# Normalised linear attention and top-one mixture-of-experts block with shared expert

A Trainium2 kernel in raw Bass, and a series of changes to it. Each change is traced through the code, then its result is given.

The kernel handles the tokens in chunks of four 128-row tiles. A step loop of `STEPS` iterations, unrolled in Python, runs on the scalar, vector, gpsimd and tensor engines and pipelines normalisation, projection, per-head attention products, a second normalisation and router logits over the chunks. Weights that need full precision from `F32R` matmuls are kept as a high and a low part in SBUF, and PSUM banks such as `ps_xT`, `ps_vk` and `setup_bank` are shared by successive uses. After the step loop, tokens are scattered into expert slots in DRAM, the experts and the shared network run in loops, and the results are gathered and added. Dependences between engines, and many within one engine, are carried by counting semaphores that are raised by finished instructions and awaited with `wait_ge`.

## The inputs

The reference program's inputs, by name, type and shape:

~~~text
L0_attn_x: float32 [4, 1024, 128]
L0_attn_Wq: float32 [128, 128]
L0_attn_bq: float32 [128]
L0_attn_Wk: float32 [128, 128]
L0_attn_bk: float32 [128]
L0_attn_Wv: float32 [128, 128]
L0_attn_bv: float32 [128]
L0_attn_Wo: float32 [128, 128]
L0_attn_bo: float32 [128]
L0_attn_m: float32 [16]
L0_ffn_router_w: float32 [16, 128]
L0_ffn_gate_up_proj: float32 [16, 128, 256]
L0_ffn_down_proj: float32 [16, 128, 128]
L0_ffn_shared_gate_w: float32 [512, 128]
L0_ffn_shared_up_w: float32 [512, 128]
L0_ffn_shared_down_w: float32 [128, 512]
~~~

## The kernel

This version passes the check below.

~~~python
from contextlib import ExitStack
import numpy as np
import concourse.bass as bass
from concourse import mybir
ALU = mybir.AluOpType
ACT = mybir.ActivationFunctionType
AX = mybir.AxisListType
F32 = mybir.dt.float32
F32R = mybir.dt.float32r
I32 = mybir.dt.int32
P = 128
def build_block(nc, x, Wq, bq, Wk, bk, Wv, bv, Wo, bo, m, router_w, gate_up, down, shared_gate, shared_up,
                shared_down, out):
    B, S, D = x.shape
    HEADS = m.shape[0]
    HD = D // HEADS
    E, _, F2 = gate_up.shape
    F = F2 // 2
    SF = shared_gate.shape[0]
    T = B * S
    NT = T // P
    TB = S // P
    Q = 4
    NQ = NT // Q
    QB = TB // Q
    KC = SF // P
    NG = -(-(NT + E - 1) // Q)
    SLOT_TILES = NG * Q
    SLOTS = SLOT_TILES * P
    QKV = 3 * D
    QRING = 2
    RING = 3
    EPS = 1e-5
    EC = 4
    C1 = 4
    assert D == P and F == P and QB == 2 and NG == 12 and KC == 4
    x_slots = nc.dram_tensor("x_slots", (SLOTS, D), F32, kind="Internal").ap()
    y_slots = nc.dram_tensor("y_slots", (SLOTS, D), F32, kind="Internal").ap()
    x_rows = x.rearrange("b (j p) d -> p (b j) d", p=P)
    out_rows = out.rearrange("b (j p) d -> p (b j) d", p=P)
    with ExitStack() as ctx:
        def sb(name, shape, dt=F32):
            return ctx.enter_context(nc.sbuf_tensor(name, shape, dt))
        def sem(name):
            return ctx.enter_context(nc.semaphore(name))
        xres = sb("xres", [P, NT, D])
        xn = sb("xn", [P, NT, D])
        hT = sb("hT", [P, 2, T], F32R)
        st1 = sb("st1", [P, NT, 6])
        mv1 = sb("mv1", [P, NT, 2])
        rs1 = sb("rs1", [P, NT])
        nm2 = sb("nm2", [P, NT])
        st2 = sb("st2", [P, NT, 6])
        mv2 = sb("mv2", [P, NT, 2])
        rs2 = sb("rs2", [P, NT])
        w_o = sb("w_o", [P, D])
        ident = sb("ident", [P, P])
        before = sb("before", [P, P])
        ones = sb("ones", [P, P])
        eps_col = sb("eps_col", [P, 1])
        zero_col = sb("zero_col", [P, 1])
        rwT = sb("rwT", [P, 2, E], F32R)
        sgT = sb("sgT", [P, 2, SF], F32R)
        suT = sb("suT", [P, 2, SF], F32R)
        sdT = sb("sdT", [P, 2, KC * D], F32R)
        w_gu = sb("w_gu", [P, 2, E, F2], F32R)
        w_dn = sb("w_dn", [P, E, D])
        top = sb("top", [P, NT])
        score = sb("score", [P, NT])
        cnt = sb("cnt", [P, E])
        tot_i = sb("tot_i", [P, E], I32)
        til_i = sb("til_i", [P, E], I32)
        til = sb("til", [P, E])
        til_end = sb("til_end", [P, E])
        base = sb("base", [P, E])
        pos_f = sb("pos_f", [P, NT])
        pos = sb("pos", [P, NT], I32)
        eid_f = sb("eid_f", [1, SLOT_TILES])
        eid = sb("eid", [1, SLOT_TILES], I32)
        rank_key = sb("rank_key", [P, NT, E])
        run_mask = sb("run_mask", [P, E, NT])
        tile_no = sb("tile_no", [1, SLOT_TILES, E])
        with ExitStack() as attention:
            def sb_a(name, shape, dt=F32):
                return attention.enter_context(nc.sbuf_tensor(name, shape, dt))
            w_raw = sb_a("w_raw", [P, 2, EC, F2])
            qkv = sb_a("qkv", [P, QRING, Q, QKV])
            sq = sb_a("sq", [P, Q, 2 * D])
            xT = sb_a("xT", [P, 2, Q * P])
            qT = sb_a("qT", [P, RING, Q * P])
            ss = sb_a("ss", [P, 2, Q, 2 * HEADS])
            rn = sb_a("rn", [P, 2, Q, 2 * HEADS])
            vkm = sb_a("vkm", [P, 2, D])
            wb = sb_a("wb", [P, 2, D])
            w_qkv = sb_a("w_qkv", [P, QKV])
            b_qkv = sb_a("b_qkv", [P, QKV])
            center = sb_a("center", [P, P])
            w_c = sb_a("w_c", [P, QKV])
            b_o = sb_a("b_o", [P, D])
            m_col = sb_a("m_col", [P, 1])
            m_tmp = sb_a("m_tmp", [P, 4])
            head_mask = sb_a("head_mask", [P, D])
            rw_in = sb_a("rw_in", [E, D])
            sg_in = sb_a("sg_in", [P, KC, D])
            su_in = sb_a("su_in", [P, KC, D])
            sd_in = sb_a("sd_in", [P, SF])
        sg_act = sb("sg_act", [P, 2, 512])
        s_act = sb("s_act", [P, 2, 512])
        s_spl = sb("s_spl", [P, 2, 2, 512], F32R)
        yT = sb("yT", [P, 512])
        xgT = sb("xgT", [P, 2, 2, Q * P], F32R)
        e_actT = sb("e_actT", [P, 2, Q * P])
        xg = sb("xg", [P, 2, Q, D])
        eg_act = sb("eg_act", [P, 2, Q, F])
        e_act = sb("e_act", [P, 2, Q, F])
        yg = sb("yg", [P, 2, Q, D])
        key = sb("key", [P, NT, E])
        ktop = sb("ktop", [P, NT])
        hot = sb("hot", [P, E, NT])
        run = sb("run", [P, E, NT])
        past = sb("past", [1, SLOT_TILES, E])
        bank = [ctx.enter_context(nc.psum_tensor(f"bank{i}", [P, 512], F32)) for i in range(4)]
        pair = ctx.enter_context(nc.psum_tensor("quad_banks", [P, 4, 512], F32))
        ps_xT, ps_qy, ps_vk, ps_log = bank
        ps_yT, ps_y = bank[0], bank[1]
        ps_gT, ps_aT, ps_yg = bank[0], bank[1], bank[2]
        setup_bank = bank[3]
        ld_x = [sem(f"ld_x{c}") for c in range(NQ)]
        ld_we = [sem(f"ld_we{n}") for n in range(E // EC)]
        ld_wd, ld_m = sem("ld_wd"), sem("ld_m")
        ld_wa, ld_ws = sem("ld_wa"), sem("ld_ws")
        we_hi, we_lo = sem("we_hi"), sem("we_lo")
        k_col, k_id, k_pool = sem("k_col"), sem("k_id"), sem("k_pool")
        z_done, zero_st = sem("z_done"), sem("zero_st")
        dch = sem("dch")
        ach = sem("ach")
        m_step = sem("m_step")
        var1, std1, rstd1 = sem("var1"), sem("std1"), sem("rstd1")
        center_rdy, wc_mm, wc_rdy, bo_add = sem("center_rdy"), sem("wc_mm"), sem("wc_rdy"), sem("bo_add")
        xT_mm, xT_sb = sem("xT_mm"), sem("xT_sb")
        qkv_mm, qkv_sb, sq_done, ss_done = sem("qkv_mm"), sem("qkv_sb"), sem("sq_done"), sem("ss_done")
        ssum, nrm, rn_rdy = sem("ssum"), sem("nrm"), sem("rn_rdy")
        v_rdy, q_rdy = sem("v_rdy"), sem("q_rdy")
        vk_mm, vkm_rdy, wb_mm, wb_rdy = sem("vk_mm"), sem("vkm_rdy"), sem("wb_mm"), sem("wb_rdy")
        qT_mm, qT_sb, y_mm, x1_rdy = sem("qT_mm"), sem("qT_sb"), sem("y_mm"), sem("x1_rdy")
        var2, std2, rstd2, h_rdy = sem("var2"), sem("std2"), sem("rstd2"), sem("h_rdy")
        su_mm, su_cp, su_lo, log_mm = sem("su_mm"), sem("su_cp"), sem("su_lo"), sem("log_mm")
        hT_rdy = sem("hT_rdy")
        top_rdy, score_rdy, hs_rdy, cnt_rdy, cnt_mm, pos_rdy, eid_rdy = (
            sem("top_rdy"), sem("score_rdy"), sem("hs_rdy"), sem("cnt_rdy"), sem("cnt_mm"), sem("pos_rdy"),
            sem("eid_rdy"))
        scat = sem("scat")
        s_gu_mm, s_silu, s_act_rdy, s_hi, s_spl_rdy, s_dn_mm = (
            sem("s_gu_mm"), sem("s_silu"), sem("s_act_rdy"), sem("s_hi"), sem("s_spl_rdy"), sem("s_dn_mm"))
        yT_sb, yT_mm, y_free = sem("yT_sb"), sem("yT_mm"), sem("y_free")
        xg_ld = [sem("xg_ld0"), sem("xg_ld1")]
        gT_mm, gT_sb, e_gu_mm, e_silu, e_act_rdy = (
            sem("gT_mm"), sem("gT_sb"), sem("e_gu_mm"), sem("e_silu"), sem("e_act_rdy"))
        gT_hi = sem("gT_hi")
        aT_mm, aT_sb, e_dn_mm, yg_rdy = sem("aT_mm"), sem("aT_sb"), sem("e_dn_mm"), sem("yg_rdy")
        yg_st = [sem("yg_st0"), sem("yg_st1")]
        gat = [sem(f"gat{c}") for c in range(NQ)]
        fin, out_st = sem("fin"), sem("out_st")
        block = ctx.enter_context(nc.Block())
        def tiles(c):
            return range(Q * c, Q * c + Q)
        STEPS = NQ + 4
        SPLIT_STEPS = (1, 3, 5, 7)
        def live(c):
            return 0 <= c < NQ
        turns = [("x", 0)] + [(kind, c) for s in range(STEPS) for kind, c in (("h", s - 4), ("x", s + 1)) if live(c)]
        turn_no = {turn: n + 1 for n, turn in enumerate(turns)}
        def slots(dram, g):
            return dram[bass.ds(g * (Q * P), Q * P), :].rearrange("(j p) d -> p j d", p=P)
        def gate_up_banks(par):
            return pair[:, 2 * par:2 * par + 2, :].rearrange("p a (b n) -> p (a b) n", b=2)
        def over_groups(step, eng):
            step(0, 0, (0,))
            step(0, 1, (1, 0))
            step(1, 0, (2, 1, 0))
            step(1, 1, (3, 2, 1, 0))
            step(2, 0)
            step(2, 1)
            with eng.Fori(3, NG // 2) as i:
                step(i, 0)
                step(i, 1)
            step(NG // 2, 0, (4, 3, 2, 1))
            step(NG // 2, 1, (4, 3, 2))
            step(NG // 2 + 1, 0, (4, 3))
            step(NG // 2 + 1, 1, (4,))
        @block.sync
        def _(sp):
            for c in range(NQ):
                sp.dma_start(xres[:, Q * c:Q * c + Q, :], x_rows[:, Q * c:Q * c + Q, :]).then_inc(ld_x[c], 16)
            sp.dma_start(sg_in[:], shared_gate.rearrange("(k f) h -> f k h", f=P)).then_inc(ld_ws, 16)
            sp.dma_start(su_in[:], shared_up.rearrange("(k f) h -> f k h", f=P)).then_inc(ld_ws, 16)
            sp.dma_start(sd_in[:], shared_down).then_inc(ld_ws, 16)
            sp.dma_start(rw_in[:], router_w).then_inc(ld_ws, 16)
            sp.wait_ge(z_done, 1)
            rows = x_slots.rearrange("(p r) d -> p (r d)", p=P)
            zeros = w_raw[:, 1].rearrange("p e n -> p (e n)")
            for i in range(SLOT_TILES * D // zeros.shape[1]):
                sp.dma_start(rows[:, i * zeros.shape[1]:(i + 1) * zeros.shape[1]], zeros).then_inc(zero_st, 16)
            for n in range(E // EC):
                if n == 1:
                    sp.wait_ge(zero_st, 16 * 6)
                if n >= 2:
                    sp.wait_ge(we_lo, n - 1)
                e = slice(n * EC, n * EC + EC)
                sp.dma_start(w_raw[:, n % 2], gate_up[e].rearrange("e h f -> h e f")).then_inc(ld_we[n], 16)
            sp.dma_start(w_dn[:], down.rearrange("e f h -> f e h")).then_inc(ld_wd, 16)
            def load_group(g, par):
                sp.dma_start(xg[:, par], slots(x_slots, g)).then_inc(xg_ld[par], 16)
            def experts(i, par, stages=(3, 2, 1, 0)):
                g = i * 2 + par
                if 0 in stages:
                    if not (isinstance(i, int) and g < 2):
                        sp.wait_ge(gT_mm, g - 1)
                    load_group(g, par)
            sp.wait_ge(scat, 16 * NT)
            over_groups(experts, sp)
            for c in range(NQ):
                sp.wait_ge(fin, c + 1)
                sp.dma_start(out_rows[:, Q * c:Q * c + Q, :], xn[:, Q * c:Q * c + Q, :]).then_inc(out_st, 16)
            sp.wait_ge(out_st, 16 * NQ)
        @block.gpsimd
        def _(pool):
            g = nc.gpsimd
            g.memset(eps_col[:], EPS)
            g.memset(zero_col[:], 0.0).then_inc(k_col, 1)
            g.memset(ident[:], 0.0)
            g.memset(before[:], 1.0)
            g.memset(ones[:], 1.0)
            g.memset(head_mask[:], 1.0)
            g.memset(run_mask[:], 1.0)
            g.memset(w_raw[:, 1], 0.0).then_inc(z_done, 1)
            pool.wait_ge(z_done, 1)
            g.affine_select(out=ident[:], in_=ident[:], compare_op=ALU.not_equal, fill=1.0, base=0,
                            pattern=[[-1, P]], channel_multiplier=1).then_inc(k_id, 1)
            g.affine_select(out=before[:], in_=before[:], compare_op=ALU.is_gt, fill=0.0, base=0,
                            pattern=[[1, P]], channel_multiplier=-1)
            g.affine_select(out=head_mask[:], in_=head_mask[:], compare_op=ALU.is_ge, fill=0.0, base=0,
                            pattern=[[-HD, HEADS], [0, HD]], channel_multiplier=1).then_inc(k_pool, 1)
            g.affine_select(out=run_mask[:], in_=run_mask[:], compare_op=ALU.not_equal, fill=0.0, base=0,
                            pattern=[[0, E], [1, NT]], channel_multiplier=0)
            g.iota(rank_key[:], pattern=[[0, NT], [-1, E]], base=E, channel_multiplier=0,
                   allow_small_or_imprecise_dtypes=True)
            g.iota(tile_no[:], pattern=[[1, SLOT_TILES], [0, E]], base=0, channel_multiplier=0,
                   allow_small_or_imprecise_dtypes=True)
            pool.wait_ge(k_pool, 1)
            g.affine_select(out=head_mask[:], in_=head_mask[:], compare_op=ALU.is_ge, fill=0.0, base=HD - 1,
                            pattern=[[HD, HEADS], [0, HD]], channel_multiplier=-1).then_inc(k_pool, 1)
            def scale_heads(c, col, r_col, done):
                pool.wait_ge(rn_rdy, c + 1)
                v = qkv[:, c % QRING, :, col:col + D].rearrange("p j (n d) -> p j n d", d=HD)
                r = rn[:, c % 2, :, r_col:r_col + HEADS].unsqueeze(3).broadcast_to([P, Q, HEADS, HD])
                g.tensor_tensor(v, v, r, ALU.mult).then_inc(done, 1)
            def add_bo(c):
                if c == 0:
                    pool.wait_ge(ld_wa, 16 * 8)
                pool.wait_ge(var1, c + 1)
                pool.wait_ge(xT_mm, turn_no["x", c])
                r = xres[:, Q * c:Q * c + Q, :]
                g.tensor_tensor(r, r, b_o[:].unsqueeze(1).broadcast_to([P, Q, D]), ALU.add).then_inc(bo_add, 1)
            def split_lo(n):
                e = slice(n * EC, n * EC + EC)
                pool.wait_ge(we_hi, n + 1)
                g.tensor_tensor(w_gu[:, 1, e, :], w_raw[:, n % 2], w_gu[:, 0, e, :].bitcast(F32), ALU.subtract
                                ).then_inc(we_lo, 1)
            for s in range(STEPS):
                if live(s - 1):
                    scale_heads(s - 1, 2 * D, HEADS, v_rdy)
                    scale_heads(s - 1, 0, 0, q_rdy)
                    add_bo(s - 1)
                if s in SPLIT_STEPS:
                    split_lo(SPLIT_STEPS.index(s))
            pool.wait_ge(zero_st, 16 * 6)
            pool.wait_ge(pos_rdy, 1)
            for t in range(NT):
                pool.wait_ge(hs_rdy, t + 1)
                g.indirect_dma_start(out=x_slots, out_offset=bass.IndirectOffsetOnAxis(ap=pos[:, t:t + 1], axis=0),
                                     in_=xn[:, t, :], in_offset=None).then_inc(scat, 16)
            for s in yg_st:
                pool.wait_ge(s, 16 * NG // 2)
            for t in range(NT):
                g.indirect_dma_start(out=xn[:, t, :], out_offset=None, in_=y_slots,
                                     in_offset=bass.IndirectOffsetOnAxis(ap=pos[:, t:t + 1], axis=0)
                                     ).then_inc(gat[t // Q], 16)
        @block.scalar
        def _(act):
            a = nc.scalar
            act.dma_start(m_col[:], m.unsqueeze(1).broadcast_to([HEADS, HD])).then_inc(ld_m, 16)
            for dst, src in ((w_qkv[:, 0:D], Wq), (w_qkv[:, D:2 * D], Wk), (w_qkv[:, 2 * D:QKV], Wv),
                             (b_qkv[:, 0:D], bq.partition_broadcast(P)), (b_qkv[:, D:2 * D], bk.partition_broadcast(P)),
                             (b_qkv[:, 2 * D:QKV], bv.partition_broadcast(P)),
                             (b_o[:], bo.partition_broadcast(P)), (w_o[:], Wo)):
                act.dma_start(dst, src).then_inc(ld_wa, 16)
            act.wait_ge(ld_m, 16)
            act.wait_ge(k_col, 1)
            a.activation(m_tmp[:, 0:1], m_col[:], ACT.Exp, bias=zero_col[:], scale=-1.0).then_inc(ach, 1)
            act.wait_ge(m_step, 1)
            a.activation(m_tmp[:, 3:4], m_tmp[:, 2:3], ACT.Exp, bias=zero_col[:],
                         scale=-float(np.log(S))).then_inc(ach, 1)
            def std(dst, mv, var, done, c):
                t = slice(Q * c, Q * c + Q)
                act.wait_ge(var, c + 1)
                a.activation(dst[:, t], mv[:, t, 1], ACT.Sqrt, bias=eps_col[:], scale=1.0).then_inc(done, 1)
            def norm_h(c):
                act.wait_ge(rstd2, c + 1)
                for t in tiles(c):
                    last = a.activation(xn[:, t, :], xres[:, t, :], ACT.Identity, bias=nm2[:, t:t + 1],
                                        scale=rs2[:, t:t + 1])
                last.then_inc(h_rdy, 1)
            def xT_copy(c):
                act.wait_ge(xT_mm, turn_no["x", c])
                if c >= 2:
                    act.wait_ge(qkv_mm, 2 * (c - 1))
                a.copy(xT[:, c % 2], ps_xT[:]).then_inc(xT_sb, 1)
            def hT_hi(c):
                act.wait_ge(xT_mm, turn_no["h", c])
                a.copy(hT[:, 0, 512 * c:512 * c + 512], ps_xT[:]).then_inc(xT_sb, 1)
            def square(c):
                act.wait_ge(qkv_sb, 2 * (c + 1))
                if c >= 1:
                    act.wait_ge(ss_done, c)
                a.activation(sq[:], qkv[:, c % QRING, :, 0:2 * D], ACT.Square).then_inc(sq_done, 1)
            def head_norms(c):
                act.wait_ge(ssum, c + 1)
                if c >= 2:
                    act.wait_ge(q_rdy, c - 1)
                a.activation(rn[:, c % 2], ss[:, c % 2], ACT.Sqrt).then_inc(nrm, 1)
            def qT_copy(c):
                act.wait_ge(qT_mm, c + 1)
                if c >= RING:
                    act.wait_ge(y_mm, c - RING + 1)
                a.copy(qT[:, c % RING], ps_qy[:]).then_inc(qT_sb, 1)
            def wb_copy(b):
                act.wait_ge(wb_mm, b + 1)
                if b >= 2:
                    act.wait_ge(y_mm, QB * (b - 1))
                a.copy(wb[:, b % 2], ps_vk[:, D:2 * D]).then_inc(wb_rdy, 1)
            def split_hi(n):
                act.wait_ge(ld_we[n], 16)
                a.copy(w_gu[:, 0, n * EC:n * EC + EC, :], w_raw[:, n % 2]).then_inc(we_hi, 1)
            def weights_hi(n):
                act.wait_ge(su_mm, n + 1)
                dst = (sgT, suT, sdT, rwT)[n][:, 0]
                a.copy(dst, setup_bank[:, 0:dst.shape[1]]).then_inc(su_cp, 1)
            act.wait_ge(wc_mm, 1)
            a.copy(w_c[:], pair[:, 0, 0:QKV]).then_inc(wc_rdy, 1)
            xT_copy(0)
            std(rs1, mv1, var1, std1, 0)
            for s in range(STEPS):
                if live(s - 1):
                    head_norms(s - 1)
                if live(s + 1):
                    std(rs1, mv1, var1, std1, s + 1)
                if live(s - 4):
                    hT_hi(s - 4)
                if 1 <= s < 5:
                    weights_hi(s - 1)
                if live(s - 3):
                    std(rs2, mv2, var2, std2, s - 3)
                if live(s + 1):
                    xT_copy(s + 1)
                if live(s - 3):
                    norm_h(s - 3)
                if live(s):
                    square(s)
                if live(s - 1):
                    qT_copy(s - 1)
                if live(s - 1) and (s - 1) % 2:
                    wb_copy((s - 1) // 2)
                if s in SPLIT_STEPS:
                    split_hi(SPLIT_STEPS.index(s))
            act.wait_ge(top_rdy, 1)
            a.activation(score[:], top[:], ACT.Sigmoid).then_inc(score_rdy, 1)
            act.wait_ge(score_rdy, 1)
            act.wait_ge(xT_mm, 2 * NQ)
            for t in range(NT):
                a.activation(xn[:, t, :], xn[:, t, :], ACT.Copy, scale=score[:, t:t + 1]).then_inc(hs_rdy, 1)
            def silu_shared(c, k):
                n = c * KC + k
                act.wait_ge(s_gu_mm, n + 1)
                a.activation(sg_act[:, k % 2], pair[:, 2 * (k % 2)], ACT.Silu).then_inc(s_silu, 1)
            def hi_shared(c, k):
                act.wait_ge(s_act_rdy, c * KC + k + 1)
                if not (isinstance(c, int) and c == 0 and k < 2):
                    act.wait_ge(s_dn_mm, c * KC + k - 1)
                a.copy(s_spl[:, k % 2, 0], s_act[:, k % 2]).then_inc(s_hi, 1)
            def yT_copy(c):
                act.wait_ge(s_dn_mm, (c + 1) * KC)
                a.copy(yT[:], ps_yT[:]).then_inc(yT_sb, 1)
            def shared(lo, hi):
                silu_shared(lo, 0)
                for k in range(1, KC):
                    silu_shared(lo, k)
                    hi_shared(lo, k - 1)
                with act.Fori(lo + 1, hi) as c:
                    silu_shared(c, 0)
                    hi_shared(c - 1, KC - 1)
                    silu_shared(c, 1)
                    hi_shared(c, 0)
                    yT_copy(c - 1)
                    for k in range(2, KC):
                        silu_shared(c, k)
                        hi_shared(c, k - 1)
                hi_shared(hi - 1, KC - 1)
                yT_copy(hi - 1)
            def experts(i, par, stages=(4, 3, 2, 1, 0)):
                g = i * 2 + par
                if 4 in stages:
                    act.wait_ge(yg_rdy, g - 3)
                    act.dma_start(slots(y_slots, g - 4), yg[:, par]).then_inc(yg_st[par], 16)
                if 3 in stages:
                    act.wait_ge(e_dn_mm, g - 2)
                    if not (isinstance(i, int) and g < 5):
                        act.wait_ge(yg_st[(par - 5) % 2], (i + (par - 5) // 2 + 1) * 16)
                    a.copy(yg[:, (par - 3) % 2].rearrange("p j d -> p (j d)"), ps_yg[:]).then_inc(yg_rdy, 1)
                if 1 in stages:
                    act.wait_ge(e_gu_mm, g)
                    a.activation(eg_act[:, (par - 1) % 2], gate_up_banks((par - 1) % 2)[:, :, 0:F],
                                 ACT.Silu).then_inc(e_silu, 1)
                if 0 in stages:
                    act.wait_ge(gT_mm, g + 1)
                    a.copy(xgT[:, par, 0], ps_gT[:]).then_inc(gT_hi, 1)
            shared(0, C1)
            over_groups(experts, act)
            shared(C1, NQ)
        @block.vector
        def _(dve):
            v = nc.vector
            links = [0]
            def link(ins):
                links[0] += 1
                ins.then_inc(dch, 1)
                dve.wait_ge(dch, links[0])
            def stats(c, st, mv, done):
                for t in tiles(c):
                    last = v.bn_stats(st[:, t, :], xres[:, t, :])
                link(last)
                for t in tiles(c):
                    last = v.bn_aggr(mv[:, t, :], st[:, t, :])
                last.then_inc(done, 1)
            def x_stats(c):
                dve.wait_ge(ld_x[c], 16)
                stats(c, st1, mv1, var1)
            def x_scales(c):
                t = slice(Q * c, Q * c + Q)
                dve.wait_ge(std1, c + 1)
                v.reciprocal(rs1[:, t], rs1[:, t]).then_inc(rstd1, 1)
            def h_scales(c):
                t = slice(Q * c, Q * c + Q)
                dve.wait_ge(std2, c + 1)
                link(v.reciprocal(rs2[:, t], rs2[:, t]))
                v.scalar_tensor_tensor(out=nm2[:, t], in0=mv2[:, t, 0], scalar=-1.0, in1=rs2[:, t], op0=ALU.mult,
                                       op1=ALU.mult).then_inc(rstd2, 1)
            def take_qkv(c):
                dve.wait_ge(rstd1, c + 1)
                if c >= QRING:
                    dve.wait_ge(qT_mm, c - QRING + 1)
                    dve.wait_ge(vk_mm, c - QRING + 1)
                for j, t in enumerate(tiles(c)):
                    if j % 2 == 0:
                        dve.wait_ge(qkv_mm, 2 * c + j // 2 + 1)
                    last = v.scalar_tensor_tensor(out=qkv[:, c % QRING, j, :], in0=pair[:, j, 0:QKV],
                                                  scalar=rs1[:, t:t + 1], in1=b_qkv[:], op0=ALU.mult, op1=ALU.add)
                    if j % 2:
                        last.then_inc(qkv_sb, 1)
            def head_sums(c):
                dve.wait_ge(sq_done, c + 1)
                if c >= 2:
                    dve.wait_ge(nrm, c - 1)
                v.tensor_reduce(ss[:, c % 2], sq[:].rearrange("p j (n d) -> p j n d", d=HD), AX.X, ALU.add
                                ).then_inc(ss_done, 1)
                dve.wait_ge(ss_done, c + 1)
                v.tensor_scalar(ss[:, c % 2], ss[:, c % 2], 1e-24, None, ALU.max).then_inc(ssum, 1)
            def inv_norms(c):
                dve.wait_ge(nrm, c + 1)
                v.reciprocal(rn[:, c % 2], rn[:, c % 2]).then_inc(rn_rdy, 1)
            def mask_vk(b):
                dve.wait_ge(vk_mm, QB * (b + 1))
                if b >= 2:
                    dve.wait_ge(wb_mm, b - 1)
                v.tensor_tensor(vkm[:, b % 2], ps_vk[:, 0:D], head_mask[:], ALU.mult).then_inc(vkm_rdy, 1)
            def add_attn(c):
                dve.wait_ge(y_mm, c + 1)
                dve.wait_ge(bo_add, c + 1)
                r = xres[:, Q * c:Q * c + Q, :]
                v.tensor_tensor(r, ps_qy[:].rearrange("p (j d) -> p j d", d=D), r, ALU.add).then_inc(x1_rdy, 1)
                dve.wait_ge(x1_rdy, c + 1)
                stats(c, st2, mv2, var2)
            def weights_lo(n):
                dve.wait_ge(su_cp, n + 1)
                w = (sgT, suT, sdT, rwT)[n]
                v.tensor_tensor(w[:, 1], setup_bank[:, 0:w.shape[2]], w[:, 0].bitcast(F32), ALU.subtract
                                ).then_inc(su_lo, 1)
            def hT_lo(c):
                dve.wait_ge(xT_sb, turn_no["h", c])
                v.tensor_tensor(hT[:, 1, 512 * c:512 * c + 512], ps_xT[:], hT[:, 0, 512 * c:512 * c + 512].bitcast(F32),
                                ALU.subtract).then_inc(hT_rdy, 1)
            dve.wait_ge(k_id, 1)
            v.tensor_scalar(center[:], ident[:], -1.0 / D, None, ALU.add).then_inc(center_rdy, 1)
            dve.wait_ge(ach, 1)
            link(v.tensor_scalar(m_tmp[:, 1:2], m_tmp[:, 0:1], 1.0, None, ALU.add))
            v.reciprocal(m_tmp[:, 2:3], m_tmp[:, 1:2]).then_inc(m_step, 1)
            dve.wait_ge(ach, 2)
            dve.wait_ge(k_pool, 2)
            link(v.tensor_scalar(head_mask[:], head_mask[:], m_tmp[:, 3:4], None, ALU.mult))
            x_stats(0)
            x_scales(0)
            x_stats(1)
            for s in range(STEPS):
                if live(s - 1):
                    head_sums(s - 1)
                if live(s + 2):
                    x_stats(s + 2)
                if live(s - 1):
                    inv_norms(s - 1)
                if live(s):
                    take_qkv(s)
                if live(s - 4):
                    hT_lo(s - 4)
                if live(s - 3):
                    add_attn(s - 3)
                if 1 <= s < 5:
                    weights_lo(s - 1)
                if live(s + 1):
                    x_scales(s + 1)
                if live(s - 3):
                    h_scales(s - 3)
                if live(s - 1) and (s - 1) % 2:
                    mask_vk((s - 1) // 2)
            v.engine_nop().then_inc(y_free, 1)
            dve.wait_ge(log_mm, NQ)
            dve.wait_ge(k_pool, 2)
            logits = ps_log[:].rearrange("p (t e) -> p t e", e=E)
            v.tensor_reduce(top[:], logits, AX.X, ALU.max).then_inc(top_rdy, 1)
            dve.wait_ge(top_rdy, 1)
            link(v.tensor_tensor(key[:], logits, top[:].unsqueeze(2).broadcast_to([P, NT, E]), ALU.is_equal))
            link(v.tensor_tensor(key[:], key[:], rank_key[:], ALU.mult))
            link(v.tensor_reduce(ktop[:], key[:], AX.X, ALU.max))
            link(v.tensor_tensor(hot[:].rearrange("p e t -> p t e"), key[:],
                                 ktop[:].unsqueeze(2).broadcast_to([P, NT, E]), ALU.is_equal))
            v.tensor_reduce(cnt[:], hot[:], AX.X, ALU.add).then_inc(cnt_rdy, 1)
            link(v.tensor_tensor_scan(run[:].rearrange("p e t -> p (e t)"), run_mask[:].rearrange("p e t -> p (e t)"),
                                      hot[:].rearrange("p e t -> p (e t)"), 0.0, ALU.mult, ALU.add))
            dve.wait_ge(cnt_mm, 1)
            link(v.tensor_scalar(tot_i[:], ps_vk[:, 32:32 + E], float(P - 1), None, ALU.add))
            link(v.tensor_scalar(til_i[:], tot_i[:], P.bit_length() - 1, None, ALU.logical_shift_right))
            link(v.tensor_copy(til[:], til_i[:]))
            link(v.tensor_tensor_scan(til_end[:], ones[:, 0:E], til[:], 0.0, ALU.mult, ALU.add))
            link(v.tensor_tensor(base[:], til_end[:], til[:], ALU.subtract))
            link(v.tensor_scalar(base[:], base[:], float(P), -1.0, ALU.mult, ALU.add))
            link(v.tensor_tensor(base[:], ps_vk[:, 0:E], base[:], ALU.add))
            link(v.tensor_tensor(run[:], run[:], base[:].unsqueeze(2).broadcast_to([P, E, NT]), ALU.add))
            link(v.tensor_tensor(run[:], run[:], hot[:], ALU.mult))
            link(v.tensor_reduce(pos_f[:], run[:].rearrange("p e t -> p t e"), AX.X, ALU.add))
            v.tensor_copy(pos[:], pos_f[:]).then_inc(pos_rdy, 1)
            link(v.tensor_tensor(past[:], til_end[0:1, :].unsqueeze(1).broadcast_to([1, SLOT_TILES, E]), tile_no[:],
                                 ALU.is_le))
            link(v.tensor_reduce(eid_f[:], past[:], AX.X, ALU.add))
            v.tensor_scalar(eid[:], eid_f[:], float(E - 1), float(D), ALU.min, ALU.mult).then_inc(eid_rdy, 1)
            def act_shared(c, k):
                dve.wait_ge(s_silu, c * KC + k + 1)
                if not (isinstance(c, int) and c == 0 and k < 2):
                    dve.wait_ge(s_spl_rdy, c * KC + k - 1)
                v.tensor_tensor(s_act[:, k % 2], pair[:, 2 * (k % 2) + 1], sg_act[:, k % 2], ALU.mult
                                ).then_inc(s_act_rdy, 1)
            def lo_shared(c, k):
                dve.wait_ge(s_hi, c * KC + k + 1)
                v.tensor_tensor(s_spl[:, k % 2, 1], s_act[:, k % 2], s_spl[:, k % 2, 0].bitcast(F32), ALU.subtract
                                ).then_inc(s_spl_rdy, 1)
            def add_shared(c):
                dve.wait_ge(yT_mm, c + 1)
                r = xres[:, bass.ds(c * Q, Q), :]
                v.tensor_tensor(r, ps_y[:].rearrange("p (j d) -> p j d", d=D), r, ALU.add).then_inc(y_free, 1)
            def shared(lo, hi):
                act_shared(lo, 0)
                for k in range(1, KC):
                    act_shared(lo, k)
                    lo_shared(lo, k - 1)
                with dve.Fori(lo + 1, hi) as c:
                    act_shared(c, 0)
                    lo_shared(c - 1, KC - 1)
                    act_shared(c, 1)
                    lo_shared(c, 0)
                    act_shared(c, 2)
                    lo_shared(c, 1)
                    add_shared(c - 1)
                    act_shared(c, 3)
                    lo_shared(c, 2)
                lo_shared(hi - 1, KC - 1)
                add_shared(hi - 1)
            def experts(i, par, stages=(3, 2, 1, 0)):
                g = i * 2 + par
                if 2 in stages:
                    dve.wait_ge(aT_mm, g - 1)
                    v.tensor_copy(e_actT[:, par], ps_aT[:]).then_inc(aT_sb, 1)
                if 1 in stages:
                    dve.wait_ge(e_silu, g)
                    v.tensor_tensor(e_act[:, (par - 1) % 2], gate_up_banks((par - 1) % 2)[:, :, F:F2],
                                    eg_act[:, (par - 1) % 2], ALU.mult).then_inc(e_act_rdy, 1)
                if 0 in stages:
                    dve.wait_ge(gT_hi, g + 1)
                    v.tensor_tensor(xgT[:, par, 1], ps_gT[:], xgT[:, par, 0].bitcast(F32), ALU.subtract
                                    ).then_inc(gT_sb, 1)
            shared(0, C1)
            over_groups(experts, dve)
            shared(C1, NQ)
            for c in range(NQ):
                dve.wait_ge(gat[c], 16 * Q)
                dve.wait_ge(y_free, NQ + 1)
                r = xn[:, Q * c:Q * c + Q, :]
                v.tensor_tensor(r, r, xres[:, Q * c:Q * c + Q, :], ALU.add).then_inc(fin, 1)
        @block.tensor
        def _(pe):
            te = nc.tensor
            pe.wait_ge(k_id, 1)
            def center_weights():
                pe.wait_ge(center_rdy, 1)
                pe.wait_ge(ld_wa, 16 * 8)
                te.matmul(pair[:, 0, 0:QKV], center[:], w_qkv[:], start=True, stop=True).then_inc(wc_mm, 1)
            def turn(src, kind, c):
                n = turn_no[kind, c]
                if kind == "x":
                    pe.wait_ge(ld_x[c], 16)
                else:
                    pe.wait_ge(h_rdy, c + 1)
                if n > 1:
                    pe.wait_ge(xT_sb, n - 1)
                    h_before = sum(k == "h" for k, _ in turns[:n - 1])
                    if h_before:
                        pe.wait_ge(hT_rdy, h_before)
                for j, t in enumerate(tiles(c)):
                    last = te.transpose(ps_xT[:, P * j:P * j + P], src[:, t, :], ident[:])
                last.then_inc(xT_mm, 1)
            def project(c):
                if c == 0:
                    pe.wait_ge(wc_rdy, 1)
                pe.wait_ge(xT_sb, turn_no["x", c])
                for j in range(Q):
                    if j % 2 == 0 and c >= 1:
                        pe.wait_ge(qkv_sb, 2 * (c - 1) + j // 2 + 1)
                    last = te.matmul(pair[:, j, 0:QKV], xT[:, c % 2, P * j:P * j + P], w_c[:], start=True, stop=True)
                    if j % 2:
                        last.then_inc(qkv_mm, 1)
            def v_by_k(c):
                b, h = divmod(c, QB)
                if h == 0 and b >= 1:
                    pe.wait_ge(wb_rdy, b)
                pe.wait_ge(v_rdy, c + 1)
                for j in range(Q):
                    last = te.matmul(ps_vk[:, 0:D], qkv[:, c % QRING, j, 2 * D:QKV], qkv[:, c % QRING, j, D:2 * D],
                                     start=(h == 0 and j == 0), stop=(h == QB - 1 and j == Q - 1))
                last.then_inc(vk_mm, 1)
            def fold_wo(b):
                pe.wait_ge(vkm_rdy, b + 1)
                te.matmul(ps_vk[:, D:2 * D], vkm[:, b % 2], w_o[:], start=True, stop=True).then_inc(wb_mm, 1)
            def turn_q(c):
                pe.wait_ge(q_rdy, c + 1)
                if c >= 2:
                    pe.wait_ge(x1_rdy, c - 1)
                if c >= 1:
                    pe.wait_ge(qT_sb, c)
                for j in range(Q):
                    last = te.transpose(ps_qy[:, P * j:P * j + P], qkv[:, c % QRING, j, 0:D], ident[:])
                last.then_inc(qT_mm, 1)
            def attend(c):
                pe.wait_ge(qT_sb, min(c + 2, NQ))
                pe.wait_ge(wb_rdy, c // QB + 1)
                if c >= 1:
                    pe.wait_ge(x1_rdy, c)
                for j in range(Q):
                    last = te.matmul(ps_qy[:, P * j:P * j + P], qT[:, c % RING, P * j:P * j + P], wb[:, c // QB % 2],
                                     start=True, stop=True)
                last.then_inc(y_mm, 1)
            def split_product(out, lhs, rhs):
                te.matmul(out, lhs[:, 0], rhs[:, 0], start=True, stop=False)
                te.matmul(out, lhs[:, 0], rhs[:, 1], start=False, stop=False)
                return te.matmul(out, lhs[:, 1], rhs[:, 0], start=False, stop=True)
            def route(c):
                pe.wait_ge(hT_rdy, c + 1)
                for t in tiles(c):
                    last = split_product(ps_log[:, E * t:E * t + E], hT[:, :, P * t:P * t + P], rwT)
                last.then_inc(log_mm, 1)
            def turn_weights(n):
                if n == 0:
                    pe.wait_ge(ld_ws, 16 * 4)
                else:
                    pe.wait_ge(su_lo, n)
                if n == 3:
                    last = te.transpose(setup_bank[:, 0:E], rw_in[:], ident[0:E, 0:E])
                else:
                    for k in range(KC):
                        src = (sg_in[:, k, :], su_in[:, k, :], sd_in[:, P * k:P * k + P])[n]
                        last = te.transpose(setup_bank[:, P * k:P * k + P], src, ident[:])
                last.then_inc(su_mm, 1)
            turn(xres, "x", 0)
            center_weights()
            for s in range(STEPS):
                if live(s):
                    project(s)
                if live(s - 4):
                    turn(xn, "h", s - 4)
                if live(s - 3):
                    attend(s - 3)
                if live(s + 1):
                    turn(xres, "x", s + 1)
                if s < 4:
                    turn_weights(s)
                if live(s - 4):
                    if s == 4:
                        pe.wait_ge(su_lo, 4)
                    route(s - 4)
                if live(s - 1):
                    v_by_k(s - 1)
                    turn_q(s - 1)
                    if (s - 1) % 2:
                        fold_wo((s - 1) // 2)
            pe.wait_ge(cnt_rdy, 1)
            te.matmul(ps_vk[:, 0:E], before[:], cnt[:], start=True, stop=True)
            te.matmul(ps_vk[:, 32:32 + E], ones[:], cnt[:], start=True, stop=True).then_inc(cnt_mm, 1)
            def gate_up_shared(c, k, first=False):
                n = c * KC + k
                if not (first and k < 2):
                    pe.wait_ge(s_act_rdy, n - 1)
                h = hT[:, :, bass.ds(c * 512, 512)]
                split_product(pair[:, 2 * (k % 2)], sgT[:, :, P * k:P * k + P], h)
                split_product(pair[:, 2 * (k % 2) + 1], suT[:, :, P * k:P * k + P], h).then_inc(s_gu_mm, 1)
            def down_shared(c, k):
                pe.wait_ge(s_spl_rdy, c * KC + k + 1)
                if k == 0 and not (isinstance(c, int) and c == 0):
                    pe.wait_ge(yT_sb, c)
                w, h = sdT[:, :, D * k:D * k + D], s_spl[:, k % 2]
                te.matmul(ps_yT[:], w[:, 0], h[:, 0], start=(k == 0), stop=False)
                te.matmul(ps_yT[:], w[:, 1], h[:, 0], start=False, stop=False)
                te.matmul(ps_yT[:], w[:, 0], h[:, 1], start=False, stop=(k == KC - 1)).then_inc(s_dn_mm, 1)
            def turn_y(c, first=False):
                pe.wait_ge(yT_sb, c + 1)
                pe.wait_ge(y_free, c + 1)
                for j in range(Q):
                    last = te.transpose(ps_y[:, P * j:P * j + P], yT[:, P * j:P * j + P], ident[:])
                last.then_inc(yT_mm, 1)
            def shared(lo, hi):
                gate_up_shared(lo, 0, lo == 0)
                gate_up_shared(lo, 1, lo == 0)
                for k in range(2, KC):
                    gate_up_shared(lo, k)
                    down_shared(lo, k - 2)
                with pe.Fori(lo + 1, hi) as c:
                    gate_up_shared(c, 0)
                    down_shared(c - 1, KC - 2)
                    gate_up_shared(c, 1)
                    down_shared(c - 1, KC - 1)
                    gate_up_shared(c, 2)
                    turn_y(c - 1)
                    down_shared(c, 0)
                    gate_up_shared(c, 3)
                    down_shared(c, 1)
                down_shared(hi - 1, KC - 2)
                down_shared(hi - 1, KC - 1)
                turn_y(hi - 1)
            def columns(g):
                _, vals = nc.values_load_multi_w_load_instructions(
                    eid[0:1, bass.ds(g * Q, Q)], engines=(mybir.EngineType.PE,), min_val=0, max_val=(E - 1) * D)
                return vals
            gu_cols = w_gu[:].rearrange("p s e c -> p s (e c)")
            dn_cols = w_dn[:].rearrange("p e c -> p (e c)")
            def experts(i, par, stages=(3, 2, 1, 0)):
                g = i * 2 + par
                if 3 in stages:
                    cols = columns(g - 3)
                    pe.wait_ge(aT_sb, g - 2)
                    if not (isinstance(g, int) and g == 3):
                        pe.wait_ge(yg_rdy, g - 3)
                    for j in range(Q):
                        mm = te.matmul(ps_yg[:, P * j:P * j + P], e_actT[:, (par - 3) % 2, P * j:P * j + P],
                                       dn_cols[:, bass.ds(cols[j], D)], start=True, stop=True)
                    mm.then_inc(e_dn_mm, 1)
                if 2 in stages:
                    pe.wait_ge(e_act_rdy, g - 1)
                    if not (isinstance(g, int) and g == 2):
                        pe.wait_ge(aT_sb, g - 2)
                    for j in range(Q):
                        mm = te.transpose(ps_aT[:, P * j:P * j + P], e_act[:, par, j, :], ident[:])
                    mm.then_inc(aT_mm, 1)
                if 1 in stages:
                    cols = columns(g - 1)
                    pe.wait_ge(gT_sb, g)
                    for j in range(Q):
                        mm = split_product(gate_up_banks((par - 1) % 2)[:, j, :],
                                           xgT[:, (par - 1) % 2, :, P * j:P * j + P],
                                           gu_cols[:, :, bass.ds(cols[j] * 2, F2)])
                    mm.then_inc(e_gu_mm, 1)
                if 0 in stages:
                    pe.wait_ge(xg_ld[par], (i + 1) * 16)
                    if not (isinstance(g, int) and g == 0):
                        pe.wait_ge(gT_sb, g)
                    for j in range(Q):
                        mm = te.transpose(ps_gT[:, P * j:P * j + P], xg[:, par, j, :], ident[:])
                    mm.then_inc(gT_mm, 1)
            shared(0, C1)
            pe.wait_ge(eid_rdy, 1)
            pe.wait_ge(we_lo, E // EC)
            pe.wait_ge(ld_wd, 16)
            over_groups(experts, pe)
            shared(C1, NQ)
_INS = ["L0_attn_x", "L0_attn_Wq", "L0_attn_bq", "L0_attn_Wk", "L0_attn_bk", "L0_attn_Wv", "L0_attn_bv", "L0_attn_Wo",
        "L0_attn_bo", "L0_attn_m", "L0_ffn_router_w", "L0_ffn_gate_up_proj", "L0_ffn_down_proj",
        "L0_ffn_shared_gate_w", "L0_ffn_shared_up_w", "L0_ffn_shared_down_w"]
def kernel(**inputs):
    import concourse.bacc as bacc
    from concourse.bass_utils import run_bass_kernel_spmd
    nc = bacc.Bacc("TRN2", target_bir_lowering=False, num_devices=1)
    arrays = {name: np.ascontiguousarray(inputs[name]) for name in _INS}
    args = [nc.dram_tensor(name, a.shape, F32, kind="ExternalInput").ap() for name, a in arrays.items()]
    out = nc.dram_tensor("out", arrays["L0_attn_x"].shape, F32, kind="ExternalOutput").ap()
    build_block(nc, *args, out)
    return run_bass_kernel_spmd(nc, [arrays], core_ids=[0]).results[0]["out"]
~~~

## The check

Each version is built for the chip and then run in the instruction-level simulator with its race detector on. The run must end, and the outputs must be finite and agree with the reference within bounds. A version can fail by a data race (a PSUM bank conflict among them), a semaphore race, a deadlock, NaN or inf, wrong values, a read of memory that it has not written, or a refusal by the build. The simulator fills memory that was never written with NaN and refuses most reads of bytes that still belong to an earlier tile.

## Change 1, to the kernel above

~~~diff
--- before.py
+++ after.py
@@ -87,6 +87,7 @@
             qkv = sb_a("qkv", [P, QRING, Q, QKV])
             sq = sb_a("sq", [P, Q, 2 * D])
             xT = sb_a("xT", [P, 2, Q * P])
+            hT_raw = sb_a("hT_raw", [P, 2, Q * P])
             qT = sb_a("qT", [P, RING, Q * P])
             ss = sb_a("ss", [P, 2, Q, 2 * HEADS])
             rn = sb_a("rn", [P, 2, Q, 2 * HEADS])
@@ -145,7 +146,7 @@
         qT_mm, qT_sb, y_mm, x1_rdy = sem("qT_mm"), sem("qT_sb"), sem("y_mm"), sem("x1_rdy")
         var2, std2, rstd2, h_rdy = sem("var2"), sem("std2"), sem("rstd2"), sem("h_rdy")
         su_mm, su_cp, su_lo, log_mm = sem("su_mm"), sem("su_cp"), sem("su_lo"), sem("log_mm")
-        hT_rdy = sem("hT_rdy")
+        hT_hi_rdy, hT_rdy = sem("hT_hi_rdy"), sem("hT_rdy")
         top_rdy, score_rdy, hs_rdy, cnt_rdy, cnt_mm, pos_rdy, eid_rdy = (
             sem("top_rdy"), sem("score_rdy"), sem("hs_rdy"), sem("cnt_rdy"), sem("cnt_mm"), sem("pos_rdy"),
             sem("eid_rdy"))
@@ -262,6 +263,10 @@
                 pool.wait_ge(xT_mm, turn_no["x", c])
                 r = xres[:, Q * c:Q * c + Q, :]
                 g.tensor_tensor(r, r, b_o[:].unsqueeze(1).broadcast_to([P, Q, D]), ALU.add).then_inc(bo_add, 1)
+            def hT_lo(c):
+                pool.wait_ge(hT_hi_rdy, c + 1)
+                g.tensor_tensor(hT[:, 1, 512 * c:512 * c + 512], hT_raw[:, c % 2],
+                                hT[:, 0, 512 * c:512 * c + 512].bitcast(F32), ALU.subtract).then_inc(hT_rdy, 1)
             def split_lo(n):
                 e = slice(n * EC, n * EC + EC)
                 pool.wait_ge(we_hi, n + 1)
@@ -272,6 +277,8 @@
                     scale_heads(s - 1, 2 * D, HEADS, v_rdy)
                     scale_heads(s - 1, 0, 0, q_rdy)
                     add_bo(s - 1)
+                if live(s - 4):
+                    hT_lo(s - 4)
                 if s in SPLIT_STEPS:
                     split_lo(SPLIT_STEPS.index(s))
             pool.wait_ge(zero_st, 16 * 6)
@@ -318,7 +325,11 @@
                 a.copy(xT[:, c % 2], ps_xT[:]).then_inc(xT_sb, 1)
             def hT_hi(c):
                 act.wait_ge(xT_mm, turn_no["h", c])
-                a.copy(hT[:, 0, 512 * c:512 * c + 512], ps_xT[:]).then_inc(xT_sb, 1)
+                if c >= 2:
+                    act.wait_ge(hT_rdy, c - 1)
+                a.copy(hT_raw[:, c % 2], ps_xT[:]).then_inc(xT_sb, 1)
+                act.wait_ge(xT_sb, turn_no["h", c])
+                a.copy(hT[:, 0, 512 * c:512 * c + 512], hT_raw[:, c % 2]).then_inc(hT_hi_rdy, 1)
             def square(c):
                 act.wait_ge(qkv_sb, 2 * (c + 1))
                 if c >= 1:
@@ -355,24 +366,23 @@
                     head_norms(s - 1)
                 if live(s + 1):
                     std(rs1, mv1, var1, std1, s + 1)
+                if s in SPLIT_STEPS:
+                    split_hi(SPLIT_STEPS.index(s))
                 if live(s - 4):
                     hT_hi(s - 4)
                 if 1 <= s < 5:
                     weights_hi(s - 1)
-                if live(s - 3):
-                    std(rs2, mv2, var2, std2, s - 3)
-                if live(s + 1):
-                    xT_copy(s + 1)
-                if live(s - 3):
-                    norm_h(s - 3)
                 if live(s):
                     square(s)
                 if live(s - 1):
                     qT_copy(s - 1)
+                if live(s + 1):
+                    xT_copy(s + 1)
+                if live(s - 3):
+                    std(rs2, mv2, var2, std2, s - 3)
+                    norm_h(s - 3)
                 if live(s - 1) and (s - 1) % 2:
                     wb_copy((s - 1) // 2)
-                if s in SPLIT_STEPS:
-                    split_hi(SPLIT_STEPS.index(s))
             act.wait_ge(top_rdy, 1)
             a.activation(score[:], top[:], ACT.Sigmoid).then_inc(score_rdy, 1)
             act.wait_ge(score_rdy, 1)
@@ -495,10 +505,6 @@
                 w = (sgT, suT, sdT, rwT)[n]
                 v.tensor_tensor(w[:, 1], setup_bank[:, 0:w.shape[2]], w[:, 0].bitcast(F32), ALU.subtract
                                 ).then_inc(su_lo, 1)
-            def hT_lo(c):
-                dve.wait_ge(xT_sb, turn_no["h", c])
-                v.tensor_tensor(hT[:, 1, 512 * c:512 * c + 512], ps_xT[:], hT[:, 0, 512 * c:512 * c + 512].bitcast(F32),
-                                ALU.subtract).then_inc(hT_rdy, 1)
             dve.wait_ge(k_id, 1)
             v.tensor_scalar(center[:], ident[:], -1.0 / D, None, ALU.add).then_inc(center_rdy, 1)
             dve.wait_ge(ach, 1)
@@ -519,18 +525,16 @@
                     inv_norms(s - 1)
                 if live(s):
                     take_qkv(s)
-                if live(s - 4):
-                    hT_lo(s - 4)
                 if live(s - 3):
                     add_attn(s - 3)
+                if live(s - 1) and (s - 1) % 2:
+                    mask_vk((s - 1) // 2)
                 if 1 <= s < 5:
                     weights_lo(s - 1)
                 if live(s + 1):
                     x_scales(s + 1)
                 if live(s - 3):
                     h_scales(s - 3)
-                if live(s - 1) and (s - 1) % 2:
-                    mask_vk((s - 1) // 2)
             v.engine_nop().then_inc(y_free, 1)
             dve.wait_ge(log_mm, NQ)
             dve.wait_ge(k_pool, 2)
@@ -629,9 +633,6 @@
                     pe.wait_ge(h_rdy, c + 1)
                 if n > 1:
                     pe.wait_ge(xT_sb, n - 1)
-                    h_before = sum(k == "h" for k, _ in turns[:n - 1])
-                    if h_before:
-                        pe.wait_ge(hT_rdy, h_before)
                 for j, t in enumerate(tiles(c)):
                     last = te.transpose(ps_xT[:, P * j:P * j + P], src[:, t, :], ident[:])
                 last.then_inc(xT_mm, 1)
@@ -705,6 +706,9 @@
                     turn(xn, "h", s - 4)
                 if live(s - 3):
                     attend(s - 3)
+                if live(s - 1):
+                    v_by_k(s - 1)
+                    turn_q(s - 1)
                 if live(s + 1):
                     turn(xres, "x", s + 1)
                 if s < 4:
@@ -714,8 +718,6 @@
                         pe.wait_ge(su_lo, 4)
                     route(s - 4)
                 if live(s - 1):
-                    v_by_k(s - 1)
-                    turn_q(s - 1)
                     if (s - 1) % 2:
                         fold_wo((s - 1) // 2)
             pe.wait_ge(cnt_rdy, 1)
~~~

The change moves `hT_lo` to gpsimd, fed through a new buffer `hT_raw`, and reorders calls in the scalar, vector and tensor step loops. Two things are to be checked: whether `xT_sb` alone protects `ps_xT` while `hT_rdy` protects each half of `hT_raw`, and whether the new orders of `v_by_k`, `turn_weights`, `mask_vk` and `weights_lo` leave no cycle of waits.

Each turn after the first writes `ps_xT` after `pe.wait_ge(xT_sb, n - 1)`. Its only readers are now `xT_copy` and the first copy in `hT_hi`, each raising `xT_sb` once. The scalar loop calls `hT_hi(s - 4)` before `xT_copy(s + 1)`, the order of `turns`, so count n - 1 means turns 1 to n - 1 are read. `hT_lo` reads SBUF only. Before a half of `hT_raw` is rewritten, `act.wait_ge(hT_rdy, c - 1)` requires `hT_lo(c - 2)` to have finished. That subtraction followed `hT_hi_rdy` at c - 1, so the scalar copy out of that half was over too.

In step 2, `mask_vk(0)` waits for `vk_mm` at 2. `v_by_k(1)` stands before `turn_weights(2)`, and what precedes it, `turn_weights(1)` with `su_lo` at 1 included, rests on vector calls ahead of `mask_vk(0)`. `weights_lo(1)` then gives `su_lo` 2. In step 4, `v_by_k(3)` serves `mask_vk(1)` before `pe.wait_ge(su_lo, 4)`. `turn_q(s - 1)` precedes the turn of chunk s + 1, as `qT_copy(s - 1)` precedes `xT_copy(s + 1)`. No wait points back.

Verdict: it passes the check.

Result: the version passed the check.

## Change 2, on top of change 1

~~~diff
--- before.py
+++ after.py
@@ -372,6 +372,12 @@
                     hT_hi(s - 4)
                 if 1 <= s < 5:
                     weights_hi(s - 1)
+                if live(s - 3):
+                    std(rs2, mv2, var2, std2, s - 3)
+                if live(s + 1):
+                    xT_copy(s + 1)
+                if live(s - 3):
+                    norm_h(s - 3)
                 if live(s):
                     square(s)
                 if live(s - 1):
~~~

The change adds calls to `std` for `rs2`, `xT_copy` and `norm_h` before `square` in the scalar step loop, and keeps those after `qT_copy`. Two things are to be checked: whether each count of `xT_sb` stands for one finished read of `ps_xT`, and whether `rs2` holds the reciprocal from `h_scales` at every `norm_h` that reads it.

`xT_copy(1)` now stands twice in scalar step 0, before and after `square(0)`, and each call raises `xT_sb`. After `xT_copy(0)`, the first of them brings the count to 2. That releases `project(1)`, whose matmuls read `xT[:, 1]`. The second call writes the same half. Its own wait is `act.wait_ge(xT_mm, turn_no["x", c])` for 2, a turn issued before `project(1)`. The `qkv_mm` wait applies only under `if c >= 2:`, and `square(0)` waits for `qkv_sb` at 2, which covers `project(0)` alone.

Nothing orders this write of `xT` after the read in `project(1)`, which is a data race. The data is at risk as well: the second call brings `xT_sb` to 3, which `project(2)` accepts although `xT_copy(2)` need not have written `xT[:, 0]`.

`std` for `rs2` also runs twice from step 3. The second call puts the standard deviation back over the reciprocal from `h_scales(0)`, and the second `norm_h(0)` waits for `rstd2` at 1, already reached, so it scales by the wrong value. The race in step 0 is met earlier.

Verdict: it fails with a data race.

Result: the version failed with a data race.

~~~text
RaceCondition: Single-core race (core 0)
WRITE(xT) without proper synchronization with prior op READ(xT) which is PE instruction #18, but this WRITE is only synchronized with PE instructions through #13.
Prior Instruction I-1763 :  PE Matmult wait:S[qkv_sb]>=1 out=[dt.float32@quad_banks_set:[[2048, 128], [1, 384]]] in=[dt.float32@w_c_set:[[384, 128], [1, 384]], dt.float32@xT_set+512:[[1024, 128], [1, 128]]] start_tensor_calc=True stop_tensor_calc=True tile_size=(128, 128) tile_position=(0, 0) 
Current Instruction I-495 : ACT TensorCopy wait:S[xT_mm]>=2 out=[dt.float32@xT_set+512:[[1024, 128], [1, 512]]] in=[dt.float32@bank0_set:[[512, 128], [1, 512]]]  update:S[xT_sb]++1
~~~

## Change 3, on top of change 1

~~~diff
--- before.py
+++ after.py
@@ -706,6 +706,8 @@
                     turn(xn, "h", s - 4)
                 if live(s - 3):
                     attend(s - 3)
+                if s < 4:
+                    turn_weights(s)
                 if live(s - 1):
                     v_by_k(s - 1)
                     turn_q(s - 1)
~~~

The change adds a `turn_weights(s)` call before `v_by_k(s - 1)` in the tensor step loop and keeps the later call. Two things are to be checked: whether each `su_mm` count tells `weights_hi` that `setup_bank` holds its own matrix undisturbed, and whether the added call's `su_lo` wait can be met before the `v_by_k` that `mask_vk` awaits.

`turn_weights(0)` now runs twice in tensor step 0, before and after `turn(xres, "x", s + 1)`. Both calls wait only for `ld_ws` at 64, transpose `sg_in` into `setup_bank` and raise `su_mm` by 1. `weights_hi(0)` in scalar step 1 runs `act.wait_ge(su_mm, n + 1)` for 1, which the first call satisfies, and copies out of `setup_bank`. The furthest tensor work the scalar engine has otherwise waited for is `xT_mm` at 2, the turn of chunk 1, issued before the second call.

So the second call's writes and this read share one PSUM bank on all four quadrants with nothing between them. The Trainium skill, "PSUM — Partial Sum Buffer", states that such a pair at one time raises a collision error and can corrupt the read.

The added `turn_weights(1)` needs `su_lo` at 1, which vector step 1 supplies. The added `turn_weights(2)` needs 2, from `weights_lo(1)` behind `mask_vk(0)`, which needs `vk_mm` at 2 from `v_by_k(1)`, now behind `turn_weights(2)`. That circle lies in step 2, after the bank conflict of step 1.

Verdict: it fails with a data race.

Result: the version failed with a data race.

~~~text
PsumBankConflict: PSUM bank conflict (core 0): Activation READ(bank3) and the earlier PE WRITE(bank3) both use PSUM bank 3, partitions 0-31, and nothing orders them: the earlier instruction is PE instruction #21 and engine Activation is only synchronized with PE instructions through #17. Two engines may not access one 2048-byte PSUM bank within the same 32-partition quadrant at the same time, reads included and whether or not their bytes overlap (here partitions 0-127 on PE and 0-127 on Activation): the bank is one single-ported RAM per partition and the hardware does not arbitrate. On trn2 the NEFF runs to completion and NRT reports TRAINIUM_NC_ERROR_TYPE_PSUM_COLLISION (NRT_EXEC_COMPLETED_WITH_ERR, code 1004), a colliding read can return corrupted data and a colliding Activation or DVE write is mostly dropped; measured for every pairing of a PE write, an Activation read or write and a DVE read or write in one block, clean across quadrants and across banks. Order the two with a semaphore wait, or put them on different banks. (neuron-cc's scheduler fences such pairs, in a pass concourse does not run; Tile serializes the accesses to each PSUM bank.)
[cut]
~~~
